# A change to a kernel

A Trainium2 kernel in raw Bass for eight cores. Each change is traced through the code before it is run; then its result is given, and at the end why.

## The inputs

From the reference program:

~~~python
kernel_name = 'mk_flamingo_gated_d2_seqx_r8_c17f87'
~~~

The reference program's inputs, by name, type and shape, before any split over the cores:

~~~text
x: float32 [8, 256, 128]
ctx_1024: float32 [8, 256, 128]
g_xattn: float32 [2]
g_ffn: float32 [2]
L0_ffn_weight: float8_e4m3fn [128, 128]
L0_ffn_weight_scale: float32 []
L0_ffn_bias: float32 [128]
L1_xattn_wq: float32 [128, 128]
L1_xattn_wk: float32 [128, 128]
L1_xattn_wv: float32 [128, 128]
L1_xattn_wo: float32 [128, 128]
L1_xattn_rel_bias: float32 [32, 16]
L1_ffn_wg: float32 [128, 8]
L1_ffn_w1: float32 [8, 128, 128]
L1_ffn_w3: float32 [8, 128, 128]
~~~

## The kernel

This version passes the check below. Parts that the changes do not touch are left out, as marked.

~~~python
import math
from contextlib import ExitStack
import numpy as np
import concourse.bass as bass
from concourse import mybir
CORES = 8
S, D, H = 256, 128, 16
DH = D // H
P = 128
NT = S // P
NE = 8
EPS = 1e-5
NBUCKETS, MAXDIST = 32, 128
FP8_MAX = 448.0
NEG = -1.0e30
HG = 4
NG = H // HG
NP = H // 2
SLOTS = 8
ROWS = SLOTS * DH
Q_HIGH, Q_MID, Q_LOW = slice(0, 3), slice(3, 6, 2), slice(4, 5)
K_HIGH, K_MID, K_LOW = slice(2, 5), slice(1, 6, 4), slice(0, 1)
MAX_SLOT = 6
UNITS0 = 3 * NG
PIECES = 4
W = NT * S - P
DVE_HEADS = (2, 5, 8, 10, 12, 14, 15)
def on_diagonal(n):
    return n % 3 == 0
def unit_heads(n):
    g, k = divmod(n, 3)
    return range(HG * g, HG * g + HG) if k == 0 else range(HG * g + 2 * (k - 1), HG * g + 2 * k)
def last_unit(p):
    return 3 * (p // 2) + 1 + p % 2
def order_of_layer0():
    at = {("table turn",): -9.0, ("table",): -8.5, ("distances",): 0.2, ("write",): 0.25, ("k1",): -4.8, ("k1 out",): -4.7}
    for i in range(PIECES):
        at["K", i] = -8.0 + 0.1 * i
        at["Q", i] = (-5.0, -4.9, 0.5, 3.2)[i]
        at["Q out", i] = (-4.95, 0.5, 2.1, 6.2)[i]
        for k in range(2):
            at["K out", i, k] = (-7.0 + k, -4.9 + 0.05 * k, 0.3 + 0.1 * k, 6.5 + 1.0 * k)[i]
    at["q high", 0], at["q high", 1], at["gates",] = -7.05, -6.4, 2.6
    at["k1 high",], at["v0",], at["k1 rest",], at["k1 middle",], at["k1 low",] = 8.2, 7.0, 12.1, 12.3, 12.6
    for n in range(UNITS0):
        at["first", n] = n
    for p in range(NP):
        at["max", p] = max(last_unit(p) + 3.05, 1.5 * p + 4.05)
        at["stack", p] = at["max", p] - 0.55
        for h in (2 * p, 2 * p + 1):
            at["second", h] = at["max", p] + min(1.05 + 0.5 * p, 2.05) + 0.75 * (h % 2)
            at["mask", h] = at["second", h] + 0.5
    for g in range(NG):
        for kb in range(NT):
            at["values", g, kb] = at["second", HG * g + HG - 1] + LAG[g] + 0.5 * kb
        at["out", g] = at["values", g, 1] + 0.6
    for g in range(NG):
        at["turn", g] = at["second", H - 1] + 0.3 + 0.01 * g if g < EARLY else at["values", NG - 1, 1] + 0.3 + 0.01 * g
    at["heads", 0], at["heads", 1] = at["out", NG - 1] - 0.01, at["out", NG - 1] + 0.5
    for i in range(PIECES):
        at["K1", i] = (17.36, 17.37, 19.1, 19.11)[i]
        for k in range(2):
            at["K1 out", i, k] = 18.4 + 0.1 * i + 0.05 * k
    for i in range(DECODE_STEPS):
        at["decode", i] = UNITS0 + 0.5 * i
    return sorted(at, key=at.get)
def order_of_layer1():
    at = {}
    for i in range(PIECES):
# ... lines 70 to 86 left out
    return sorted(at, key=at.get)
DECODE_STEPS = 9
EARLY = 2
LAG = (4.2, 3.2, 2.2, 1.2)
WARM = 12
PB = 3
DVE_STACKS = (range(NP), ())
DVE_Q = ((0, 1, 3), (0,))
ORDER0, ORDER1 = order_of_layer0(), order_of_layer1()
TOTAL = dict(
    ldx=16, ldn=16, ldt=16, ldrel=16, ldonehot=16, ldgates=32, ldw8=48, ldwk=16, ldwv=16, ldwq=16, ldwo=16,
    ldwg=16, ldw1=16, ldw3=16, distw=16, table=16 * NG, outw=16 * NT,
    rmax=1, tabT=1, tabTt=1, tab=1, distp=1, dist=1, tg=1, half=1, blank=5, filled=10, ident=6, blank1=2, masked=1, warm=1, decode=DECODE_STEPS,
    stats0=5, stats1=5, stats2=5, stats3=5, rstd0=1, rstd1=1, rstd2=1, rstd3=1, xn0=2, d1=2, center=1, wc=6, wcc=7,
    q0hi=2, q0dup=2, q0parts=4, q0low=2, k0hi=1, k0dup=1, k0parts=1, k0mid=1, k0low=1,
    q1hi=2, q1dup=2, q1parts=4, q1low=2, k1hi=1, k1rest=1, k1mid=1, k1low=1,
    K0t=4, K0a=6, K0v=2, Q0t=4, Q0a=1, Q0v=3, K1t=4, K1s=8, Q1t=4, Q1a=3, Q1v=1,
    s0=UNITS0, max0=UNITS0, B0t=NP, B0v=NP, st0=H, exp0=H, pm0=H, av0=NG, ocv0=NG, oT0=NG,
    s1=H, max1=H, B1t=NP, B1a=NP, st1=H, exp1=H, pmp1=H - len(DVE_HEADS), pmv1=len(DVE_HEADS), av1=NG, oc1=2, ocv1=2, oT1=NG,
    v0c=1, k1p=1, k1c=1, v1p=1, v1c=1, rd0=4, at0=4, x1=2, x1b=2, b8g=1,
    scale=5, xsw=1, fp8=8, qz=2, qzT=2, qzc=2, ff=2, x2=2, x2T=2, x2c=2, q1p=2, qs=1, qsa=1,
    rd1=4, at1=4, atT=2, atc=1, atv=1, wo=2, x3=2, x3T=2, x3c=1, x3v=1, lg=1, lgs=1, nm1=1, by_rs=4, above=2, ties=1, rank=1, gexp=2, gk=1,
    gsum=3, h1=4, h3=4, th=4, sil=4, ev=5, dga=8, mix=5, acc=1, part=2, y=2,
)
def gated_two_layer_kernel(nc, x, ctx_n, ctx_t, g_x, g_f, w8, w8s, b8, wq, wk, wv, wo, rel, wg, w1, w3,
                           onehot, out):
    f32, bf16, i32, u8 = mybir.dt.float32, mybir.dt.bfloat16, mybir.dt.int32, mybir.dt.uint8
    ALU, ACT, AX = mybir.AluOpType, mybir.ActivationFunctionType, mybir.AxisListType
    SCALE = 1.0 / math.sqrt(DH)
    dist_d = nc.dram_tensor("bias_by_distance", [H, 2 * S], f32).ap()
    with ExitStack() as ctx:
        def sb(name, shape, dt=f32):
            return ctx.enter_context(nc.sbuf_tensor(name, shape, dt))
        def pb(name):
            return ctx.enter_context(nc.psum_tensor(name, [P, 512], f32))
        sems = {n: ctx.enter_context(nc.semaphore(n)) for n in TOTAL}
        idf, idb = sb("idf", [P, P]), sb("idb", [P, P], bf16)
        causal = sb("causal", [P, HG, P], bf16)
        minus_half, before = sb("minus_half", [P, NT]), sb("before", [P, NE, NE])
# ... lines 126 to 129 left out
        g_s, tg, half = sb("g_s", [P, 4]), sb("tg", [P, 4]), sb("half", [P, 1])
        i1, i2, i3 = (sb(f"code{i}", [D, D], i32) for i in range(3))
        fa, fb, fc = (sb(f"field{i}", [D, D]) for i in range(3))
        relT, rmax, tabT, tab = sb("relT", [H, NBUCKETS]), sb("rmax", [H, 1]), sb("tabT", [H, NBUCKETS]), sb("tab", [NBUCKETS, H])
        onehot_s, dist = sb("onehot_s", [NBUCKETS, 2 * S]), sb("dist", [H, 2 * S])
# ... lines 135 to 140 left out
        d1, center = sb("d1", [P, NT, D]), sb("center", [P, P])
        x1, x1b, x2, x3, b8g = sb("x1", [P, NT, D]), sb("x1b", [P, NT, D]), sb("x2", [P, NT, D]), sb("x3", [P, NT, D]), sb("b8g", [P, D])
        qx, kx = ([sb(f"{n}x{i}", [P, NT * H, SLOTS, DH], bf16) for i in range(2)] for n in "qk")
        rq, rk = ([sb(f"r{n}{i}", [P, NT * H, DH]) for i in range(2)] for n in "qk")
        k1f = sb("k1f", [P, NT, D])
        qA, qB = ([sb(f"{n}{i}", [P, NP, S], bf16) for i in range(2)] for n in ("qA", "qB"))
        kS = [sb(f"kS{i}", [P, H, S], bf16) for i in range(2)]
        vals = [sb(f"vals{i}", [P, NT, H, DH + 1]) for i in range(2)]
        probs = [sb("probs0", [P, PB, HG, S + P]), sb("probs1", [P, PB, HG, NT * S])]
        o = [sb(f"o{i}", [P, NG, S]) for i in range(2)]
        rd, at = [sb(f"rd{i}", [P, NT, H]) for i in range(2)], [sb(f"at{i}", [P, NT, D]) for i in range(2)]
        amax, xs, inv, xsw = (sb(n, [P, NT]) for n in ("amax", "xs", "inv", "xsw"))
        yq, mg, qz = sb("yq", [P, NT, D]), sb("mg", [P, NT, D]), sb("qz", [P, NT, D], bf16)
# ... lines 154 to 160 left out
        pS, pE, pO, pX = ([pb(f"p{n}{i}") for i in range(2)] for n in "SEOX")
        half_bf = {id(t): t[:, :].bitcast(bf16) for t in pS + pE + pO + pX}
        pS.append(pX[1])
        scratch, blank = sb("scratch", [P, NT]), sb("blank", [P, 512], bf16)
        block = ctx.enter_context(nc.Block())
        def by_head(t):
            return t[:, :, :].rearrange("p c (h e) -> p (c h) e", e=DH)
        def slots(t, which):
            return t[:, :, which, :]
        HALF = NT * H // 2
        def query_row(c, h):
            return h // (H // 2) * HALF + c * (H // 2) + h % (H // 2)
        def key_row(c, h):
            return c * H + h
        def half_of(t, i):
            return t[:, :, i * D // 2:(i + 1) * D // 2].rearrange("p c (h e) -> p c h e", e=DH)
        def half_slots(t, i, which):
            return t[:, i * HALF:(i + 1) * HALF, which, :]
        def out_copied(layer, g):
            if layer == 0:
                return "ocv0", g + 1
            return ("oc1", g + 1) if g < 2 else ("ocv1", g - 1)
        def repeated(t, n):
            return t.unsqueeze(2).to_broadcast([P, t.shape[1], n, DH])
        def piece(t, i):
            return t[:, 2 * i:2 * i + 2, :].rearrange("p a s -> p (a s)")
        def queries_bank(layer, i):
            return (((pS[0], ("S", 0)), (pX[0], "X0"), (pE[0], ("E", 0)), (pO[0], ("O", 0))),
                    ((pE[0], ("E", 0)), (pE[1], ("E", 1)), (pX[0], "X0"), (pE[0], ("E", 0))))[layer][i]
        def keys_bank(i):
            return ((pE[0], ("E", 0)), (pE[1], ("E", 1)), (pO[0], ("O", 0)), (pO[1], ("O", 1)))[i]
        def queries_copied(layer, i):
            by_dve = i in DVE_Q[layer]
            return f"Q{layer}v" if by_dve else f"Q{layer}a", sum((j in DVE_Q[layer]) == by_dve for j in range(i + 1))
        def keys_copied(i):
            return "K0v" if i == 1 else "K0a", (2, 2, 4, 6)[i]
        def maxima_copied(layer, p):
            by_dve = p in DVE_STACKS[layer]
            return f"B{layer}v" if by_dve else f"B{layer}a", sum((j in DVE_STACKS[layer]) == by_dve for j in range(p + 1))
        def product_banks(t):
            return ((pX[0], "X0"), (pX[1], "X1")) if t == 2 else ((pS[t % 2], ("S", t % 2)), (pE[t % 2], ("E", t % 2))) if t < 2 else \
                ((pS[0], ("S", 0)), (pE[0], ("E", 0)))
        def queries_turned(layer, i):
            return half_bf[id(queries_bank(layer, i)[0])][:, 0:2 * S]
        def keys_turned(bank, k):
            return half_bf[id(bank)][rows_of(k), 0:2 * S].rearrange("p (a s) -> p a s", a=2)
        def rows_of(k):
            return slice(ROWS * k, ROWS * (k + 1))
        def key_piece(layer, i, k):
            return kS[layer][rows_of(k), 4 * i + k:4 * i + 4:2, :]
        def other_rows(layer, k):
            return kS[layer][rows_of(1 - k), k::2, :].bitcast(f32)
        def bias_of(h):
            a = ebias[:, h, 0:S]
            return bass.AP(a.tensor, a.offset, [a.ap[0], [P, NT], [1, S]])
        @block.sync
        def _(sp):
            def load(dst, src, sem):
                sp.dma_start(dst, src).then_inc(sems[sem], 16)
            load(x_s[:, :, :], x.rearrange("(c p) d -> p c d", p=P), "ldx")
            load(relT[:, :], rel, "ldrel")
# ... lines 222 to 235 left out
            sp.wait_ge(sems["dist"], TOTAL["dist"])
# ... lines 237 to 246 left out
        def _(act):
            def copy(dst, src, sem):
                nc.scalar.activation(dst, src, ACT.Copy).then_inc(sems[sem], 1)
            act.dma_start(ctxn[:, :, :], ctx_n.rearrange("(c p) d -> p c d", p=P)).then_inc(sems["ldn"], 16)
            act.wait_ge(sems["filled"], 1)
            nc.scalar.activation(scratch[:, :], minus_half[:, :], ACT.Exp).then_inc(sems["warm"], 1)
            def exponentials(layer, h):
                g, j = divmod(h, HG)
                if j == 0 and g >= PB:
                    act.wait_ge(sems[f"av{layer}"], g - PB + 1)
                act.wait_ge(sems[f"st{layer}"], h + 1)
                n = NT * S if layer else S + P
                nc.scalar.activation(probs[layer][:, g % PB, j, :], pE[h % 2][:, 0:n], ACT.Exp,
                                     scale=1.0 if layer else SCALE).then_inc(sems[f"exp{layer}"], 1)
            def query_copies(layer, i):
                act.wait_ge(sems[f"q{layer}hi"], i + 1)
                copy(half_slots(qx[layer], i, slice(1, 3)), repeated(half_slots(qx[layer], i, 0), 2), f"q{layer}dup")
            def common(layer, item):
                kind, i = item[0], item[1] if len(item) > 1 else None
                if kind == "Q out" and i not in DVE_Q[layer]:
                    act.wait_ge(sems[f"Q{layer}t"], i + 1)
                    copy(piece(qA[layer], i), queries_turned(layer, i), f"Q{layer}a")
                elif kind == "stack" and i not in DVE_STACKS[layer]:
                    act.wait_ge(sems[f"B{layer}t"], i + 1)
                    copy(qB[layer][:, i, :], half_bf[id(pX[0])][:, 0:S], f"B{layer}a")
                elif kind == "second":
                    exponentials(layer, i)
                elif kind == "out" and layer and i < 2:
                    act.wait_ge(sems[f"av{layer}"], i + 1)
                    copy(o[layer][:, i, :], pO[i % 2][:, 0:S], f"oc{layer}")
# ... lines 277 to 279 left out
            copy(slots(kx[0], K_MID), repeated(rk[0][:, :, :], 2), "k0mid")
            act.wait_ge(sems["rmax"], TOTAL["rmax"])
            nc.scalar.activation(tabT[:, :], relT[:, :], ACT.Exp, bias=rmax[:, 0:1]).then_inc(sems["tabT"], 1)
            for item in ORDER0:
                common(0, item)
                if item[0] == "K out" and item[1] != 1:
                    act.wait_ge(sems["K0t"], item[1] + 1)
                    copy(key_piece(0, *item[1:]), keys_turned(keys_bank(item[1])[0], item[2]), "K0a")
                elif item[0] == "q high":
                    query_copies(0, item[1])
                elif item[0] == "k1 out":
                    act.wait_ge(sems["k1p"], 1)
                    copy(k1f[:, :, :].rearrange("p c d -> p (c d)"), pS[1][:, 0:S], "k1c")
                elif item[0] == "k1 high":
# ... lines 294 to 296 left out
                elif item[0] == "gates":
                    act.wait_ge(sems["ldgates"], TOTAL["ldgates"])
                    nc.scalar.activation(tg[:, :], g_s[:, :], ACT.Tanh).then_inc(sems["tg"], 1)
                elif item[0] == "table":
                    act.wait_ge(sems["tabTt"], TOTAL["tabTt"])
                    copy(tab[:, :], pS[1][0:NBUCKETS, 0:H], "tab")
                elif item[0] == "write":
                    act.wait_ge(sems["distp"], TOTAL["distp"])
                    copy(dist[:, :], pX[1][0:H, :], "dist")
                elif item[0] == "K1 out":
                    i, k = item[1:]
                    act.wait_ge(sems["K1t"], i + 1)
                    if i == 0:
                        act.wait_ge(sems["blank1"], TOTAL["blank1"])
                    copy(key_piece(1, i, k), keys_turned((pS + pE)[i if i < 2 else i + 1], k), "K1s")
            act.wait_ge(sems["wc"], 2)
            copy(wqc[:, :], pS[0][:, 0:D], "wcc")
            copy(wgc[:, :], pS[0][:, D:D + NE], "wcc")
            for i, (w, bank) in enumerate(((w1c, pS[1]), (w1c, pE[0]), (w3c, pE[1]), (w3c, pS[0]))):
                act.wait_ge(sems["wc"], 3 + i)
                copy(w[:, i % 2 * 4 * D:(i % 2 + 1) * 4 * D], bank[:, :], "wcc")
            act.wait_ge(sems["ldwo"], TOTAL["ldwo"])
            nc.scalar.activation(wog[:, :], wo_s[:, :], ACT.Copy, scale=tg[:, 1:2]).then_inc(sems["wcc"], 1)
            act.wait_ge(sems["v1p"], 1)
            copy(vals[1][:, :, :, 0:DH], pE[0][:, 0:S].rearrange("p (c h e) -> p c h e", c=NT, h=H), "v1c")
# ... lines 322 to 328 left out
            act.wait_ge(sems["q1p"], 2)
            nc.scalar.activation(xn[2][:, 1, :], pS[1][:, 0:D], ACT.Copy, scale=rs[2][:, 1:2]).then_inc(sems["qsa"], 1)
            for i in range(2):
                query_copies(1, i)
# ... lines 333 to 338 left out
            def half_tanh(t):
                act.wait_ge(sems["h1"], t + 1)
                if t >= 2:
                    act.wait_ge(sems["sil"], t - 1)
                nc.scalar.activation(th[:, t % 2, :], product_banks(t)[0][0][:, :], ACT.Tanh, scale=rh[:, t // 2:t // 2 + 1]).then_inc(sems["th"], 1)
            def diagonals(t):
                for j in range(4):
                    e = 4 * (t % 2) + j
                    nc.scalar.activation(diag[:, t - 2, j, :], idf[:, :], ACT.Copy, scale=gk[:, 1, e:e + 1]).then_inc(sems["dga"], 1)
# ... lines 348 to 360 left out
        def _(pool):
            def fill(ins):
                ins.then_inc(sems["filled"], 1)
            fill(pool.memset(minus_half[:, :], -0.5))
            fill(pool.memset(blank[:, :], 0.0))
            for t in (idb, idf):
                pool.memset(t[:, :], 1.0).then_inc(sems["ident"], 1)
            pool.wait_ge(sems["ident"], 2)
            for t in (idb, idf):
                pool.affine_select(out=t[:, :], in_=t[:, :], compare_op=ALU.is_ge, fill=0.0, base=0,
                                   pattern=[[1, P]], channel_multiplier=-1).then_inc(sems["ident"], 1)
            pool.wait_ge(sems["ident"], 4)
            for t in (idb, idf):
                pool.affine_select(out=t[:, :], in_=t[:, :], compare_op=ALU.is_ge, fill=0.0, base=0,
                                   pattern=[[-1, P]], channel_multiplier=1).then_inc(sems["ident"], 1)
            pool.wait_ge(sems["blank"], 1)
            fill(pool.memset(kx[0][:, :, MAX_SLOT, 0:1], 1.0))
            pool.wait_ge(sems["filled"], 3)
            fill(pool.memset(other_rows(0, 1), 0.0))
            pool.wait_ge(sems["filled"], 4)
            def root(i):
                pool.wait_ge(sems[f"stats{i}"], TOTAL[f"stats{i}"])
                r = rs[i] if i < 3 else rh
                pool.tensor_tensor(r[:, :], r[:, :], minus_half[:, :], ALU.pow).then_inc(sems[f"rstd{i}"], 1)
            root(0)
            pool.wait_ge(sems["k0mid"], 1)
            pool.tensor_tensor(kx[0][:, :, K_LOW.start, :], rk[0][:, :, :], kx[0][:, :, K_MID.start, :],
                               ALU.subtract).then_inc(sems["k0low"], 1)
            fill(pool.memset(causal[:, :, :], 0.0))
            pool.wait_ge(sems["filled"], 5)
            fill(pool.affine_select(out=causal[:, :, :], in_=causal[:, :, :], compare_op=ALU.is_ge, fill=NEG, base=0,
                                    pattern=[[0, HG], [-1, P]], channel_multiplier=1))
            for t in vals:
                fill(pool.memset(t[:, :, :, DH:DH + 1], 1.0))
            pool.wait_ge(sems["blank"], 3)
            fill(pool.memset(kx[1][:, :, MAX_SLOT, 0:1], 1.0))
            fill(pool.memset(before[:, :, :], 1.0))
            pool.wait_ge(sems["filled"], TOTAL["filled"])
            pool.affine_select(out=before[:, :, :], in_=before[:, :, :], compare_op=ALU.is_gt, fill=0.0, base=0,
                               pattern=[[1, NE], [-1, NE]], channel_multiplier=0).then_inc(sems["masked"], 1)
            for ready, k in (("masked", 0), ("blank1", 1)):
                pool.wait_ge(sems[ready], 1)
                pool.memset(other_rows(1, k), 0.0).then_inc(sems["blank1"], 1)
            pool.wait_ge(sems["blank1"], TOTAL["blank1"])
            for item in ORDER0:
                if item[0] == "mask":
                    h = item[1]
                    pool.wait_ge(sems["exp0"], h + 1)
                    pu = probs[0][:, h // HG % PB, h % HG, :].rearrange("p (b t) -> p b t", t=P)[:, 0:3:2, :]
                    pool.affine_select(out=pu, in_=pu, compare_op=ALU.is_ge, fill=0.0, base=0,
                                       pattern=[[0, NT], [1, P]], channel_multiplier=-1).then_inc(sems["pm0"], 1)
            pool.tensor_scalar(center[:, :], idf[:, :], 1.0 / D, None, ALU.subtract).then_inc(sems["center"], 1)
            pool.wait_ge(sems["tg"], TOTAL["tg"])
            pool.wait_ge(sems["ldw8"], TOTAL["ldw8"])
            pool.tensor_scalar(b8g[:, :], b8_s[:, :], tg[:, 2:3], None, ALU.mult).then_inc(sems["b8g"], 1)
            root(1)
            pool.wait_ge(sems["b8g"], TOTAL["b8g"])
# ... lines 418 to 427 left out
            pool.wait_ge(sems["half"], TOTAL["half"])
# ... lines 429 to 433 left out
            pool.tensor_tensor(nmr[:, :], nm1[:, :], rs[3][:, :], ALU.mult).then_inc(sems["by_rs"], 1)
            pool.tensor_scalar(rsq[:, :], rs[3][:, :], half[:, 0:1], None, ALU.mult).then_inc(sems["by_rs"], 1)
            pool.wait_ge(sems["by_rs"], 3)
            pool.tensor_tensor(rsq[:, :], rsq[:, :], rs[3][:, :], ALU.mult).then_inc(sems["by_rs"], 1)
# ... lines 438 to 448 left out
        def _(dve):
            v = nc.vector
            def raised(ins, sem):
                ins.then_inc(sems[sem], 1)
            for t in (kx[0], qx[0], kx[1], qx[1]):
                raised(v.memset(t[:, :, MAX_SLOT:, :].rearrange("p n s e -> p n (s e)").bitcast(f32), 0.0), "blank")
            raised(v.memset(other_rows(0, 0), 0.0), "blank")
            def stats(i, src, ready):
                for c in range(NT):
                    if ready:
                        dve.wait_ge(sems[ready], c + 1)
                    v.bn_stats(bn[i][:, c, :], src[:, c, :]).then_inc(sems[f"stats{i}"], 1)
                for c in range(NT):
                    dve.wait_ge(sems[f"stats{i}"], c + 1)
                    v.bn_aggr(mv[i][:, c, :], bn[i][:, c, :]).then_inc(sems[f"stats{i}"], 1)
                dve.wait_ge(sems[f"stats{i}"], 2 * NT)
                if i < 3:
                    v.tensor_scalar(rs[i][:, :], mv[i][:, :, 1], EPS, None, ALU.add).then_inc(sems[f"stats{i}"], 1)
                else:
                    v.tensor_scalar(rh[:, :], mv[i][:, :, 1], EPS, 4.0, ALU.add, ALU.mult).then_inc(sems[f"stats{i}"], 1)
            def normalise(i, src):
                dve.wait_ge(sems[f"rstd{i}"], TOTAL[f"rstd{i}"])
                for c in range(NT):
                    v.tensor_scalar(xn[i][:, c, :], src[:, c, :], mv[i][:, c, 0:1], rs[i][:, c:c + 1],
                                    ALU.subtract, ALU.mult).then_inc(sems[f"xn{i}"], 1)
            def split_queries(layer, src):
                q, t, r = f"q{layer}", qx[layer], rq[layer]
                def slot(i, which):
                    return half_slots(t, i, which).rearrange("p (c h) e -> p c h e", c=NT)
                def rests(i):
                    return r[:, i * HALF:(i + 1) * HALF, :]
                def high(i):
                    v.tensor_copy(slot(i, 0), half_of(src, i)).then_inc(sems[q + "hi"], 1)
                def rest(i):
                    dve.wait_ge(sems[q + "hi"], i + 1)
                    v.tensor_tensor(rests(i).rearrange("p (c h) e -> p c h e", c=NT), half_of(src, i), slot(i, 0),
                                    ALU.subtract).then_inc(sems[q + "parts"], 1)
                def middle(i):
                    dve.wait_ge(sems[q + "parts"], 2 * i + 1)
                    v.tensor_copy(half_slots(t, i, Q_MID), repeated(rests(i), 2)).then_inc(sems[q + "parts"], 1)
                def low(i):
                    dve.wait_ge(sems[q + "parts"], 2 * i + 2)
                    v.tensor_tensor(half_slots(t, i, Q_LOW.start), rests(i), half_slots(t, i, Q_MID.start),
                                    ALU.subtract).then_inc(sems[q + "low"], 1)
# ... lines 493 to 507 left out
            v.tensor_reduce(rmax[:, :], relT[:, :], AX.X, ALU.max, negate=True).then_inc(sems["rmax"], 1)
# ... lines 509 to 515 left out
                    dve.wait_ge(sems["decode"], step)
# ... lines 517 to 528 left out
            def stack_piece(layer, i):
                dve.wait_ge(sems[f"Q{layer}t"], i + 1)
                v.tensor_copy(piece(qA[layer], i), queries_turned(layer, i)).then_inc(sems[f"Q{layer}v"], 1)
            def stack_maxima(layer, p):
                dve.wait_ge(sems[f"B{layer}t"], p + 1)
                v.tensor_copy(qB[layer][:, p, :], half_bf[id(pX[0])][:, 0:S]).then_inc(sems[f"B{layer}v"], 1)
            def maxima(layer, n):
                dve.wait_ge(sems[f"s{layer}"], n + 1)
                slot = qx[layer][:, :, MAX_SLOT, 0]
                if layer:
                    dst, width = slot[:, query_row(0, n):query_row(1, n) + 1:H // 2], S
                else:
                    c, hs = 0 if on_diagonal(n) else 1, unit_heads(n)
                    dst, width = slot[:, query_row(c, hs.start):query_row(c, hs.start) + len(hs)], P if on_diagonal(n) else S
                v.tensor_reduce(dst, pS[n % 3][:, :].rearrange("p (n k) -> p n k", k=width), AX.X, ALU.max,
                                negate=True).then_inc(sems[f"max{layer}"], 1)
            def out_copy(layer, g):
                dve.wait_ge(sems[f"av{layer}"], g + 1)
                v.tensor_copy(o[layer][:, g, :], pO[g % 2][:, 0:S]).then_inc(sems[f"ocv{layer}"], 1)
            def heads_out(layer, last):
                hs = slice(HG * EARLY, H) if last else slice(0, HG * EARLY)
                n = hs.stop - hs.start
                dve.wait_ge(sems[f"oT{layer}"], NG if last else EARLY)
                ot = [pX[c][:, :].rearrange("p (h r) -> p h r", h=H)[:, hs, :] for c in range(NT)]
                for c in range(NT):
                    v.reciprocal(rd[layer][:, c, hs], ot[c][:, :, DH]).then_inc(sems[f"rd{layer}"], 1)
                for c in range(NT):
                    dve.wait_ge(sems[f"rd{layer}"], c + 1 + (NT if last else 0))
                    v.tensor_tensor(at[layer][:, c, :].rearrange("p (h e) -> p h e", h=H)[:, hs, :], ot[c][:, :, 0:DH],
                                    rd[layer][:, c, hs].unsqueeze(2).to_broadcast([P, n, DH]), ALU.mult).then_inc(sems[f"at{layer}"], 1)
            for item in ORDER0:
                if item[0] == "Q out" and item[1] in DVE_Q[0]:
                    stack_piece(0, item[1])
                elif item[0] == "K out" and item[1] == 1:
                    dve.wait_ge(sems["K0t"], item[1] + 1)
                    v.tensor_copy(key_piece(0, *item[1:]), keys_turned(keys_bank(item[1])[0], item[2])).then_inc(sems["K0v"], 1)
                elif item[0] == "first":
                    maxima(0, item[1])
                elif item[0] == "stack" and item[1] in DVE_STACKS[0]:
                    stack_maxima(0, item[1])
                elif item[0] == "k1 rest":
                    dve.wait_ge(sems["k1hi"], 1)
# ... lines 571 to 584 left out
            dve.wait_ge(sems["tg"], TOTAL["tg"])
            raised(v.tensor_scalar(half[:, :], tg[:, 3:4], 0.5, None, ALU.mult), "half")
# ... lines 587 to 666 left out
            dve.wait_ge(sems["masked"], TOTAL["masked"])
# ... lines 668 to 673 left out
            def silu(t):
                dve.wait_ge(sems["th"], t + 1)
                v.scalar_tensor_tensor(out=sil[:, t % 2, :], in0=th[:, t % 2, :], scalar=1.0, in1=product_banks(t)[0][0][:, :],
                                       op0=ALU.add, op1=ALU.mult).then_inc(sems["sil"], 1)
            def experts(t, cols=slice(0, 4 * D)):
                dve.wait_ge(sems["sil"], t + 1)
                dve.wait_ge(sems["h3"], t + 1)
                v.tensor_tensor(ev[:, t, :, :].rearrange("p e d -> p (e d)")[:, cols], sil[:, t % 2, cols], product_banks(t)[1][0][:, cols],
                                ALU.mult).then_inc(sems["ev"], 1)
# ... lines 683 to 714 left out
        def _(pe):
            mm, tr = nc.tensor.matmul, nc.tensor.transpose
            read_by = {}
            def take(bank, sem=None, k=None):
                if bank in read_by:
                    reader, count = read_by[bank]
                    pe.wait_ge(sems[reader], count)
                read_by[bank] = (sem, k)
            def turn_piece(bank, src, row, i, sem):
                dst = half_bf[id(bank)]
                for a in range(2):
                    for c in range(NT):
                        n = row(c, 2 * (2 * i + a))
                        last = tr(dst[:, a * S + c * P:a * S + (c + 1) * P], src[:, n:n + 2, :, :].rearrange("p h s e -> p (h s e)"), idb[:, :])
                last.then_inc(sems[sem], 1)
            def turn_queries(layer, i):
                if i % 2 == 0:
                    pe.wait_ge(sems[f"q{layer}dup"], i // 2 + 1)
                    pe.wait_ge(sems[f"q{layer}low"], i // 2 + 1)
                bank, name = queries_bank(layer, i)
                take(name, *queries_copied(layer, i))
                turn_piece(bank, qx[layer], query_row, i, f"Q{layer}t")
            def operands(layer, stack, h):
                return stack[layer][:, h // 2, :], kS[layer][:, h, :]
            def first_pass(layer, n):
                dst = pS[n % 3]
                take("X1" if n % 3 == 2 else ("S", n % 3), f"max{layer}", n + 1)
                if layer == 0 and n == 0:
                    pe.wait_ge(sems["filled"], 6)
                if layer == 0 and n % 3 == 0:
                    copied, k = keys_copied(n // 3)
                    pe.wait_ge(sems[copied], k)
                    copied, k = queries_copied(0, n // 3)
                    pe.wait_ge(sems[copied], k)
                if layer and n % HG == 0:
                    copied, k = queries_copied(1, n // HG)
                    pe.wait_ge(sems[copied], k)
                if layer:
                    q, k = operands(1, qA, n)
                    for c in range(NT):
                        last = mm(dst[:, c * S:(c + 1) * S], q[:, c * P:(c + 1) * P], k, start=True, stop=True)
                elif on_diagonal(n):
                    mm(dst[:, :], idb[:, :], causal[:, :, :].rearrange("p h k -> p (h k)"), start=True, stop=False, skip_group_check=True)
                    for j, h in enumerate(unit_heads(n)):
                        q, k = operands(0, qA, h)
                        last = mm(dst[:, j * P:(j + 1) * P], q[:, 0:P], k[:, 0:P], start=False, stop=(j == HG - 1), skip_group_check=True)
                else:
                    diagonal = dst[:, :].rearrange("p (h k) -> p h k", k=S)[:, :, P:S]
                    mm(diagonal, idb[:, :], causal[:, 0:2, :], start=True, stop=False, skip_group_check=True)
                    for j, h in enumerate(unit_heads(n)):
                        q, k = operands(0, qA, h)
                        last = mm(dst[:, j * S:(j + 1) * S], q[:, P:S], k, start=False, stop=(j == 1), skip_group_check=True)
                last.then_inc(sems[f"s{layer}"], 1)
            def turn_maxima(layer, p):
                take("X0", *maxima_copied(layer, p))
                pe.wait_ge(sems[f"max{layer}"], 2 * p + 2 if layer else last_unit(p) + 1)
                dst = half_bf[id(pX[0])]
                for c in range(NT):
                    n = query_row(c, 2 * p)
                    last = tr(dst[:, c * P:(c + 1) * P], qx[layer][:, n:n + 2, :, :].rearrange("p h s e -> p (h s e)"), idb[:, :])
                last.then_inc(sems[f"B{layer}t"], 1)
            def second_pass(layer, h):
                dst = pE[h % 2]
                take(("E", h % 2), f"exp{layer}", h + 1)
                copied, k = maxima_copied(layer, h // 2)
                pe.wait_ge(sems[copied], k)
                q, k = operands(layer, qB, h)
                mm(dst[:, 0:S], k[:, 0:P], q, start=True, stop=True)
                if layer:
                    last = mm(dst[:, S:2 * S], k[:, P:S], q, start=True, stop=True)
                else:
                    last = mm(dst[:, S:S + P], k[:, P:S], q[:, P:S], start=True, stop=True)
                last.then_inc(sems[f"st{layer}"], 1)
# ... lines 788 to 791 left out
                        pe.wait_ge(sems["filled"], TOTAL["filled"])
# ... lines 793 to 812 left out
            def turn_heads(layer, g):
                copied, k = out_copied(layer, g)
                pe.wait_ge(sems[copied], k)
                if g in (0, EARLY):
                    for c in range(NT):
                        take(f"X{c}", f"at{layer}", NT if g == 0 else NT + c + 1)
                for c in range(NT):
                    last = tr(pX[c][:, g * P:(g + 1) * P], o[layer][:, g, c * P:(c + 1) * P], idf[:, :])
                last.then_inc(sems[f"oT{layer}"], 1)
            def turn(dst, src, ident_, ready, sem):
                for c in range(NT):
                    pe.wait_ge(sems[ready], c + 1)
                    last = tr(dst[:, c * P:(c + 1) * P], src[:, c, :], ident_)
                last.then_inc(sems[sem], 1)
            def by_token(dst, lhs, w, sem):
                for c in range(NT):
                    last = mm(dst[:, c * D:(c + 1) * D], lhs[:, c * P:(c + 1) * P], w[:, :], start=True, stop=True)
                last.then_inc(sems[sem], 1)
            def common(layer, item):
                kind, i = item[0], item[1] if len(item) > 1 else None
                if kind == "Q":
                    turn_queries(layer, i)
                elif kind == "first":
                    first_pass(layer, i)
                elif kind == "max":
                    turn_maxima(layer, i)
                elif kind == "second":
                    second_pass(layer, i)
                elif kind == "values":
                    values(layer, i, item[2])
                elif kind == "turn":
                    turn_heads(layer, i)
            pe.wait_ge(sems["filled"], 2)
            for i in range(WARM):
                mm(pS[i % 2][:, :], blank[:, 0:P], blank[:, :], start=True, stop=True)
            pe.wait_ge(sems["ident"], TOTAL["ident"])
            for item in ORDER0:
                if item[0] == "K":
                    if item[1] == 0:
                        pe.wait_ge(sems["blank"], TOTAL["blank"])
                        pe.wait_ge(sems["filled"], 4)
                        pe.wait_ge(sems["k0dup"], 1)
                        pe.wait_ge(sems["k0low"], 1)
                    bank, name = keys_bank(item[1])
                    take(name, *keys_copied(item[1]))
                    turn_piece(bank, kx[0], key_row, item[1], "K0t")
                elif item[0] == "k1":
# ... lines 860 to 863 left out
                elif item[0] == "table turn":
                    take(("S", 1), "tab", 1)
                    pe.wait_ge(sems["tabT"], TOTAL["tabT"])
                    tr(pS[1][0:NBUCKETS, 0:H], tabT[:, :], idf[0:H, 0:H]).then_inc(sems["tabTt"], 1)
                elif item[0] == "K1":
                    i = item[1]
                    if i == 0:
                        pe.wait_ge(sems["k1low"], TOTAL["k1low"])
                    take(("S", i) if i < 2 else ("E", i - 2), "K1s", 2 * (i + 1))
                    turn_piece((pS + pE)[i if i < 2 else i + 1], kx[1], key_row, i, "K1t")
                elif item[0] == "distances":
                    take("X1", "dist", 1)
                    pe.wait_ge(sems["ldonehot"], TOTAL["ldonehot"])
                    mm(pX[1][0:H, :], tab[:, :], onehot_s[:, :], start=True, stop=True).then_inc(sems["distp"], 1)
                else:
                    common(0, item)
            pe.wait_ge(sems["center"], TOTAL["center"])
            pe.wait_ge(sems["ldwq"], TOTAL["ldwq"])
            take(("S", 0), "wcc", 2)
            mm(pS[0][:, 0:D], center[:, :], wq_s[:, :], start=True, stop=True).then_inc(sems["wc"], 1)
            pe.wait_ge(sems["ldwg"], TOTAL["ldwg"])
            mm(pS[0][:, D:D + NE], center[:, :], wg_s[:, :], start=True, stop=True).then_inc(sems["wc"], 1)
            pe.wait_ge(sems["ldw1"], TOTAL["ldw1"])
            pe.wait_ge(sems["ldw3"], TOTAL["ldw3"])
            for i, (w, bank, name) in enumerate(((w1_s, pS[1], ("S", 1)), (w1_s, pE[0], ("E", 0)), (w3_s, pE[1], ("E", 1)), (w3_s, pS[0], ("S", 0)))):
                take(name, "wcc", 3 + i)
                mm(bank[:, :], center[:, :], w[:, i % 2 * 4:i % 2 * 4 + 4, :].rearrange("p e d -> p (e d)"), start=True, stop=True).then_inc(sems["wc"], 1)
            pe.wait_ge(sems["ldwv"], TOTAL["ldwv"])
            take(("E", 0), "v1c", 1)
# ... lines 893 to 897 left out
            pe.wait_ge(sems["decode"], TOTAL["decode"])
# ... lines 899 to 910 left out
            pe.wait_ge(sems["K1s"], TOTAL["K1s"])
# ... lines 912 to 933 left out
            def expert_products(t):
                c, cols = t // 2, slice(t % 2 * 4 * D, (t % 2 + 1) * 4 * D)
                for (bank, name), w, sem, freed in zip(product_banks(t), (w1c, w3c), ("h1", "h3"), ("sil", "ev")):
                    take(name, freed, t + 1)
                    mm(bank[:, :], x3T[:, c * P:(c + 1) * P], w[:, cols], start=True, stop=True).then_inc(sems[sem], 1)
            def expert_sum(t):
                pe.wait_ge(sems["dga"], 4 * (t - 1))
                for j in range(4):
                    if j % 2 == 0:
                        pe.wait_ge(sems["ev"], t + 1 + (j // 2 if t == 3 else 0))
                    last = mm(pO[1][:, 0:D], diag[:, t - 2, j, :], ev[:, t, j, :], start=(t == 2 and j == 0), stop=(t == 3 and j == 3))
                if t == 3:
                    last.then_inc(sems["acc"], 1)
# ... lines 947 to 951 left out
def kernel(**inputs):
# ... lines 953 to 977 left out
    args = [nc.dram_tensor(n, per_core[0][n].shape, _mybir.dt.from_np(per_core[0][n].dtype), kind="ExternalInput").ap()
            for n in arguments]
    args.append(nc.dram_tensor("out", (S, D), _mybir.dt.float32, kind="ExternalOutput").ap())
# ... lines 981 to 984 left out
~~~

## The check

Each version is built for the chip and then run in the instruction-level simulator with its race detector on. The run must end, and the outputs must be finite and agree with the reference within bounds. A version can fail by a data race, a semaphore race, a deadlock, NaN or inf, wrong values, a read of memory that it has not written, or a refusal by the build. The simulator fills memory that was never written with NaN and refuses most reads of bytes that still belong to an earlier tile.

## Change 1, to the kernel above

~~~diff
--- before.py
+++ after.py
@@ -26,29 +26,31 @@
 W = NT * S - P
 DVE_HEADS = (2, 5, 8, 10, 12, 14, 15)
 def on_diagonal(n):
-    return n % 3 == 0
+    return n % 6 in (2, 3)
 def unit_heads(n):
-    g, k = divmod(n, 3)
-    return range(HG * g, HG * g + HG) if k == 0 else range(HG * g + 2 * (k - 1), HG * g + 2 * k)
+    half, k = divmod(n, 6)
+    if k in (2, 3):
+        return range(2 * HG * half + k - 2, 2 * HG * (half + 1), 2)
+    first = HG * (2 * half + k // 4) + k % 2
+    return range(first, first + 3, 2)
 def last_unit(p):
-    return 3 * (p // 2) + 1 + p % 2
+    return 6 * (p // 4) + (3, 5)[p // 2 % 2]
 def order_of_layer0():
     at = {("table turn",): -9.0, ("table",): -8.5, ("distances",): 0.2, ("write",): 0.25, ("k1",): -4.8, ("k1 out",): -4.7}
     for i in range(PIECES):
         at["K", i] = -8.0 + 0.1 * i
         at["Q", i] = (-5.0, -4.9, 0.5, 3.2)[i]
         at["Q out", i] = (-4.95, 0.5, 2.1, 6.2)[i]
-        for k in range(2):
-            at["K out", i, k] = (-7.0 + k, -4.9 + 0.05 * k, 0.3 + 0.1 * k, 6.5 + 1.0 * k)[i]
+        at["K out", i] = (-7.0, -4.9, 0.3, 6.5)[i]
     at["q high", 0], at["q high", 1], at["gates",] = -7.05, -6.4, 2.6
     at["k1 high",], at["v0",], at["k1 rest",], at["k1 middle",], at["k1 low",] = 8.2, 7.0, 12.1, 12.3, 12.6
     for n in range(UNITS0):
         at["first", n] = n
     for p in range(NP):
-        at["max", p] = max(last_unit(p) + 3.05, 1.5 * p + 4.05)
+        at["max", p] = (6.05, 7.2, 8.4, 9.6, 12.05, 12.9, 14.05, 15.0)[p]
         at["stack", p] = at["max", p] - 0.55
         for h in (2 * p, 2 * p + 1):
-            at["second", h] = at["max", p] + min(1.05 + 0.5 * p, 2.05) + 0.75 * (h % 2)
+            at["second", h] = at["max", p] + min(1.05 + 0.5 * p, 2.05) + 0.6 * (h % 2)
             at["mask", h] = at["second", h] + 0.5
     for g in range(NG):
         for kb in range(NT):
@@ -59,8 +61,7 @@
     at["heads", 0], at["heads", 1] = at["out", NG - 1] - 0.01, at["out", NG - 1] + 0.5
     for i in range(PIECES):
         at["K1", i] = (17.36, 17.37, 19.1, 19.11)[i]
-        for k in range(2):
-            at["K1 out", i, k] = 18.4 + 0.1 * i + 0.05 * k
+        at["K1 out", i] = 18.4 + 0.1 * i
     for i in range(DECODE_STEPS):
         at["decode", i] = UNITS0 + 0.5 * i
     return sorted(at, key=at.get)
@@ -96,11 +97,11 @@
 TOTAL = dict(
     ldx=16, ldn=16, ldt=16, ldrel=16, ldonehot=16, ldgates=32, ldw8=48, ldwk=16, ldwv=16, ldwq=16, ldwo=16,
     ldwg=16, ldw1=16, ldw3=16, distw=16, table=16 * NG, outw=16 * NT,
-    rmax=1, tabT=1, tabTt=1, tab=1, distp=1, dist=1, tg=1, half=1, blank=5, filled=10, ident=6, blank1=2, masked=1, warm=1, decode=DECODE_STEPS,
+    rmax=1, tabT=1, tabTt=1, tab=1, distp=1, dist=1, tg=1, half=1, blank=4, filled=9, ident=6, masked=1, warm=1, decode=DECODE_STEPS,
     stats0=5, stats1=5, stats2=5, stats3=5, rstd0=1, rstd1=1, rstd2=1, rstd3=1, xn0=2, d1=2, center=1, wc=6, wcc=7,
     q0hi=2, q0dup=2, q0parts=4, q0low=2, k0hi=1, k0dup=1, k0parts=1, k0mid=1, k0low=1,
     q1hi=2, q1dup=2, q1parts=4, q1low=2, k1hi=1, k1rest=1, k1mid=1, k1low=1,
-    K0t=4, K0a=6, K0v=2, Q0t=4, Q0a=1, Q0v=3, K1t=4, K1s=8, Q1t=4, Q1a=3, Q1v=1,
+    K0t=4, K0a=3, K0v=1, Q0t=4, Q0a=1, Q0v=3, K1t=4, K1s=4, Q1t=4, Q1a=3, Q1v=1,
     s0=UNITS0, max0=UNITS0, B0t=NP, B0v=NP, st0=H, exp0=H, pm0=H, av0=NG, ocv0=NG, oT0=NG,
     s1=H, max1=H, B1t=NP, B1a=NP, st1=H, exp1=H, pmp1=H - len(DVE_HEADS), pmv1=len(DVE_HEADS), av1=NG, oc1=2, ocv1=2, oT1=NG,
     v0c=1, k1p=1, k1c=1, v1p=1, v1c=1, rd0=4, at0=4, x1=2, x1b=2, b8g=1,
@@ -144,7 +145,7 @@
         rq, rk = ([sb(f"r{n}{i}", [P, NT * H, DH]) for i in range(2)] for n in "qk")
         k1f = sb("k1f", [P, NT, D])
         qA, qB = ([sb(f"{n}{i}", [P, NP, S], bf16) for i in range(2)] for n in ("qA", "qB"))
-        kS = [sb(f"kS{i}", [P, H, S], bf16) for i in range(2)]
+        kS = [sb(f"kS{i}", [P, NP, S], bf16) for i in range(2)]
         vals = [sb(f"vals{i}", [P, NT, H, DH + 1]) for i in range(2)]
         probs = [sb("probs0", [P, PB, HG, S + P]), sb("probs1", [P, PB, HG, NT * S])]
         o = [sb(f"o{i}", [P, NG, S]) for i in range(2)]
@@ -193,7 +194,7 @@
             by_dve = i in DVE_Q[layer]
             return f"Q{layer}v" if by_dve else f"Q{layer}a", sum((j in DVE_Q[layer]) == by_dve for j in range(i + 1))
         def keys_copied(i):
-            return "K0v" if i == 1 else "K0a", (2, 2, 4, 6)[i]
+            return "K0v" if i == 1 else "K0a", (1, 1, 2, 3)[i]
         def maxima_copied(layer, p):
             by_dve = p in DVE_STACKS[layer]
             return f"B{layer}v" if by_dve else f"B{layer}a", sum((j in DVE_STACKS[layer]) == by_dve for j in range(p + 1))
@@ -202,14 +203,10 @@
                 ((pS[0], ("S", 0)), (pE[0], ("E", 0)))
         def queries_turned(layer, i):
             return half_bf[id(queries_bank(layer, i)[0])][:, 0:2 * S]
-        def keys_turned(bank, k):
-            return half_bf[id(bank)][rows_of(k), 0:2 * S].rearrange("p (a s) -> p a s", a=2)
+        def keys_turned(bank):
+            return half_bf[id(bank)][:, 0:2 * S]
         def rows_of(k):
             return slice(ROWS * k, ROWS * (k + 1))
-        def key_piece(layer, i, k):
-            return kS[layer][rows_of(k), 4 * i + k:4 * i + 4:2, :]
-        def other_rows(layer, k):
-            return kS[layer][rows_of(1 - k), k::2, :].bitcast(f32)
         def bias_of(h):
             a = ebias[:, h, 0:S]
             return bass.AP(a.tensor, a.offset, [a.ap[0], [P, NT], [1, S]])
@@ -284,7 +281,7 @@
                 common(0, item)
                 if item[0] == "K out" and item[1] != 1:
                     act.wait_ge(sems["K0t"], item[1] + 1)
-                    copy(key_piece(0, *item[1:]), keys_turned(keys_bank(item[1])[0], item[2]), "K0a")
+                    copy(piece(kS[0], item[1]), keys_turned(keys_bank(item[1])[0]), "K0a")
                 elif item[0] == "q high":
                     query_copies(0, item[1])
                 elif item[0] == "k1 out":
@@ -304,11 +301,9 @@
                     act.wait_ge(sems["distp"], TOTAL["distp"])
                     copy(dist[:, :], pX[1][0:H, :], "dist")
                 elif item[0] == "K1 out":
-                    i, k = item[1:]
+                    i = item[1]
                     act.wait_ge(sems["K1t"], i + 1)
-                    if i == 0:
-                        act.wait_ge(sems["blank1"], TOTAL["blank1"])
-                    copy(key_piece(1, i, k), keys_turned((pS + pE)[i if i < 2 else i + 1], k), "K1s")
+                    copy(piece(kS[1], i), keys_turned((pS + pE)[i if i < 2 else i + 1]), "K1s")
             act.wait_ge(sems["wc"], 2)
             copy(wqc[:, :], pS[0][:, 0:D], "wcc")
             copy(wgc[:, :], pS[0][:, D:D + NE], "wcc")
@@ -375,9 +370,6 @@
                                    pattern=[[-1, P]], channel_multiplier=1).then_inc(sems["ident"], 1)
             pool.wait_ge(sems["blank"], 1)
             fill(pool.memset(kx[0][:, :, MAX_SLOT, 0:1], 1.0))
-            pool.wait_ge(sems["filled"], 3)
-            fill(pool.memset(other_rows(0, 1), 0.0))
-            pool.wait_ge(sems["filled"], 4)
             def root(i):
                 pool.wait_ge(sems[f"stats{i}"], TOTAL[f"stats{i}"])
                 r = rs[i] if i < 3 else rh
@@ -387,7 +379,7 @@
             pool.tensor_tensor(kx[0][:, :, K_LOW.start, :], rk[0][:, :, :], kx[0][:, :, K_MID.start, :],
                                ALU.subtract).then_inc(sems["k0low"], 1)
             fill(pool.memset(causal[:, :, :], 0.0))
-            pool.wait_ge(sems["filled"], 5)
+            pool.wait_ge(sems["filled"], 4)
             fill(pool.affine_select(out=causal[:, :, :], in_=causal[:, :, :], compare_op=ALU.is_ge, fill=NEG, base=0,
                                     pattern=[[0, HG], [-1, P]], channel_multiplier=1))
             for t in vals:
@@ -398,10 +390,6 @@
             pool.wait_ge(sems["filled"], TOTAL["filled"])
             pool.affine_select(out=before[:, :, :], in_=before[:, :, :], compare_op=ALU.is_gt, fill=0.0, base=0,
                                pattern=[[1, NE], [-1, NE]], channel_multiplier=0).then_inc(sems["masked"], 1)
-            for ready, k in (("masked", 0), ("blank1", 1)):
-                pool.wait_ge(sems[ready], 1)
-                pool.memset(other_rows(1, k), 0.0).then_inc(sems["blank1"], 1)
-            pool.wait_ge(sems["blank1"], TOTAL["blank1"])
             for item in ORDER0:
                 if item[0] == "mask":
                     h = item[1]
@@ -452,7 +440,6 @@
                 ins.then_inc(sems[sem], 1)
             for t in (kx[0], qx[0], kx[1], qx[1]):
                 raised(v.memset(t[:, :, MAX_SLOT:, :].rearrange("p n s e -> p n (s e)").bitcast(f32), 0.0), "blank")
-            raised(v.memset(other_rows(0, 0), 0.0), "blank")
             def stats(i, src, ready):
                 for c in range(NT):
                     if ready:
@@ -539,7 +526,7 @@
                     dst, width = slot[:, query_row(0, n):query_row(1, n) + 1:H // 2], S
                 else:
                     c, hs = 0 if on_diagonal(n) else 1, unit_heads(n)
-                    dst, width = slot[:, query_row(c, hs.start):query_row(c, hs.start) + len(hs)], P if on_diagonal(n) else S
+                    dst, width = slot[:, query_row(c, hs.start):query_row(c, hs[-1]) + 1:2], P if on_diagonal(n) else S
                 v.tensor_reduce(dst, pS[n % 3][:, :].rearrange("p (n k) -> p n k", k=width), AX.X, ALU.max,
                                 negate=True).then_inc(sems[f"max{layer}"], 1)
             def out_copy(layer, g):
@@ -561,7 +548,7 @@
                     stack_piece(0, item[1])
                 elif item[0] == "K out" and item[1] == 1:
                     dve.wait_ge(sems["K0t"], item[1] + 1)
-                    v.tensor_copy(key_piece(0, *item[1:]), keys_turned(keys_bank(item[1])[0], item[2])).then_inc(sems["K0v"], 1)
+                    v.tensor_copy(piece(kS[0], item[1]), keys_turned(keys_bank(item[1])[0])).then_inc(sems["K0v"], 1)
                 elif item[0] == "first":
                     maxima(0, item[1])
                 elif item[0] == "stack" and item[1] in DVE_STACKS[0]:
@@ -735,16 +722,17 @@
                 take(name, *queries_copied(layer, i))
                 turn_piece(bank, qx[layer], query_row, i, f"Q{layer}t")
             def operands(layer, stack, h):
-                return stack[layer][:, h // 2, :], kS[layer][:, h, :]
+                return stack[layer][rows_of(h % 2), h // 2, :], kS[layer][rows_of(h % 2), h // 2, :]
             def first_pass(layer, n):
                 dst = pS[n % 3]
                 take("X1" if n % 3 == 2 else ("S", n % 3), f"max{layer}", n + 1)
                 if layer == 0 and n == 0:
-                    pe.wait_ge(sems["filled"], 6)
-                if layer == 0 and n % 3 == 0:
-                    copied, k = keys_copied(n // 3)
+                    pe.wait_ge(sems["filled"], 5)
+                if layer == 0 and n % 6 in (0, 2):
+                    i = 2 * (n // 6) + n % 6 // 2
+                    copied, k = keys_copied(i)
                     pe.wait_ge(sems[copied], k)
-                    copied, k = queries_copied(0, n // 3)
+                    copied, k = queries_copied(0, i)
                     pe.wait_ge(sems[copied], k)
                 if layer and n % HG == 0:
                     copied, k = queries_copied(1, n // HG)
@@ -850,7 +838,7 @@
                 if item[0] == "K":
                     if item[1] == 0:
                         pe.wait_ge(sems["blank"], TOTAL["blank"])
-                        pe.wait_ge(sems["filled"], 4)
+                        pe.wait_ge(sems["filled"], 3)
                         pe.wait_ge(sems["k0dup"], 1)
                         pe.wait_ge(sems["k0low"], 1)
                     bank, name = keys_bank(item[1])
@@ -869,7 +857,7 @@
                     i = item[1]
                     if i == 0:
                         pe.wait_ge(sems["k1low"], TOTAL["k1low"])
-                    take(("S", i) if i < 2 else ("E", i - 2), "K1s", 2 * (i + 1))
+                    take(("S", i) if i < 2 else ("E", i - 2), "K1s", i + 1)
                     turn_piece((pS + pE)[i if i < 2 else i + 1], kx[1], key_row, i, "K1t")
                 elif item[0] == "distances":
                     take("X1", "dist", 1)
~~~

### Trace

1. Hunks in order.
 - `on_diagonal`, `unit_heads`, `last_unit`: regroup the 12 layer-0 units by head parity.
 - `order_of_layer0`: one `K out` and one `K1 out` per piece; new `max` and `second` times.
 - `TOTAL`: blank 4, filled 9, blank1 gone, K0a 3, K0v 1, K1s 4.
 - `kS`: [P, NP, S] instead of [P, H, S].
 - `keys_copied`, `keys_turned`; `key_piece` and `other_rows` removed.
 - ACT key copies: whole 128-row pieces; the `blank1` wait goes.
 - Pool: three `other_rows` memsets and their waits go; the causal wait becomes 4.
 - DVE: one memset goes; `maxima` output steps by 2; key copy by piece.
 - PE: `operands` take 64 rows; `first_pass` waits, `filled` thresholds and the K1 `take` count change.

2. Units by hand. n=0: heads 0,2; n=1: 1,3; n=2: 0,2,4,6 (diagonal); n=3: 1,3,5,7; n=4: `first`=4, heads 4,6; n=5: 5,7. n=6..11 repeat this for heads 8..15. Each head gets one diagonal and one off-diagonal unit. `last_unit`: p=0,1 gives 3; p=2,3 gives 5; p=4,5 gives 9; p=6,7 gives 11. Heads 4..7 end in unit 5, so the maxima waits of 4, 6, 10 and 12 cover all needed units.

3. `maxima` output. `query_row(c,h) = h//8*16 + c*8 + h%8`. Unit 3: rows 1..7 step 2, four rows, and 512/128=4 sources. Unit 10 (c=1, heads 12,14): rows 28 and 30, two rows, and 512/256=2. Shapes agree and source order is head order. Could a write overlap a row that `turn_maxima` reads? For p=0 the rows are 0,1,8,9, read after max0>=4; later units 4,5 write rows 12..15, and the second half writes rows 16 and up. Even as whole spans these miss.

4. Does a query turn read `MAX_SLOT` after a maximum is written there? PE issues Q1 at -4.9, Q2 at 0.5 and Q3 at 3.2. Unit 2 is the first to write any of heads 4..7, after `s0`>=3; unit 6 is the first for heads 8 up. The Trainium skill's TensorE page has matmuls complete in program order, so those increments cover the earlier turns.

5. Key layout. `turn_piece` puts the even head in rows 0..63 and the odd in 64..127, with columns a*256+c*128. `piece(kS[0], i)` is [:, 2i:2i+2, :] flattened to 512 columns; `keys_turned` is [:, 0:512] of a bf16 view. Head h is found at `rows_of(h % 2), h // 2`, the same halves as in `qA` and `qB`. The old zeroed other half is no longer contracted, so no unwritten or nonzero row enters. Both operands start at partition 0 or 64, which are legal row tiles.

6. Do two row tiles now meet in one PSUM bank? The Trainium skill's PSUM page says that writes from different row tiles of one mode into one bank × quadrant collide. Within a unit all heads share parity, so only one 64-row tile follows the mask. The mask matmul `idb` is a full-height 128-row matmul: its row groups include those of the tile that follows, so it is not another tile running beside it, and matmuls complete in order. Units 2 (even) and 5 (odd) both use pX[1], but `take("X1", "max0", n + 1)` makes unit 5 wait for max0>=3. `second_pass` uses pE[h % 2], so each bank keeps one parity, and reuse also waits on exp. Layer 1 has one head per bank, with the same `take`. This closes.

7. Accumulation: unit 0's mask has start=True on columns 128..255 and 384..511; heads with start=False overwrite the cleared columns and add onto the mask. Diagonal units mask all 512 columns. Unchanged in effect.

8. Key and query waits. n=0,2,6,8 give i=0,1,2,3. Keys: K0a 1, K0v 1, K0a 2, K0a 3; ACT copies pieces 0,2,3 in that order, DVE piece 1. Queries: Q0v 1, Q0v 2, Q0a 1, Q0v 3. Unit 2 is first to need piece 1, unit 8 first to need piece 3. `take` in Q3 on O0 waits K0a 2, copied by ACT at 0.3. K1: counts 1..4 for pieces 0..3, total 4, with banks S0, S1, E0, E1 on both sides.

9. `filled`: minus_half 1, blank 2, kx0 ones 3, causal memset 4, causal select 5, vals 6 and 7, kx1 8, before 9. The waits 2, 3, 4, 5 and 9 each name the intended write. `blank` has four memsets. No printed wait on `blank1` remains.

10. Removed Pool waits. `root(0)` reads `minus_half`, formerly behind filled>=4. What orders it now? Pool still waits ident>=2 and >=4, whose increments come from later Pool instructions. The Trainium skill's GPSIMD page says a core starts N+1 after finishing its share of N, and completion needs all eight cores; so a later instruction's count implies the earlier memset has landed. That page's stale-read warning concerns a different core's partitions with no wait; here a wait stands between. ACT's filled>=1 wait likewise rests on Pool increments arriving in order. `center` reads idf after exp0, which follows PE's ident 6.

11. Deadlock in the new order. DVE `stack 0` (5.5) waits for PE `max 0` (6.05); PE before it needs max0>=4, which DVE gave in first 3. `stack 1` (6.65) needs `max 1` (7.2): PE passes first 7 (max0>=5) and second 0 (B0v 1), both served. `stack 4` (11.5) needs 12.05: PE needs first 11 (max0>=9) and second 4..6 (B0v 4), served. `stack 6` (13.5) needs 14.05: values 0 wants masks of heads 0..3. `stack 7` (14.45) needs 15.0: second 8..10 use stacks 4,5.

12. Second times run 7.1, 7.7, 8.75, 9.35, ... 14.1, 14.7, 14.95, 15.55, 16.1, 16.7, 17.05, 17.65, monotone in h, so the exp0 counts hold. exp of head 12 (16.1) waits av0>=1; values 0 ends near 14.05. K1 out 0 (18.4) follows K1 (17.36) and second 15. Turns 2,3 wait for heads 0 and outs at 19.95 as DVE lists them. No cycle appears.

13. Left out: parts of `decode`, `values`, `split_queries` and `order_of_layer1`, and the handling of `v0`.

14. Weighing: no fault was followed to a failure. The riskiest new access is the 64-row matmul pair sharing PSUM banks; parity grouping in `unit_heads` plus `take(...)` closes it. Next is the `minus_half` read, ordered by `pool.wait_ge(sems["ident"], 4)`. The forecast is that the version should pass.

Verdict before the run: it passes the check (chance of passing: 84 in 100).

### Result

The version passed the check. It also gave the right result on a Trainium2 chip.

## Why change 1 passed

A near version failed with a data race:

~~~text
PsumBankConflict: PSUM bank conflict (core 0): PE WRITE(pE1) and the earlier Activation READ(pE1) both use PSUM bank 3, partitions 0-31, and nothing orders them: the earlier instruction is Activation instruction #19 and engine PE is only synchronized with Activation instructions through #18.
Prior Instruction I-117 : ACT Activation wait:S[st0]>=2 out=[dt.float32@probs0_set+384:[[4608, 128], [1, 384]]] in=[dt.float32@pE1_set:[[512, 128], [1, 384]], 0, 0.35355339059327373, 0] func=ActivationFunctionType.Exp  update:S[exp0]++1
[cut]
~~~

From that version to this one:

~~~diff
--- before.py
+++ after.py
@@ -48,8 +48,8 @@
         at["first", n] = n
     for p in range(NP):
-        at["max", p] = max(last_unit(p) + 3.05, 1.5 * p + 4.05)
+        at["max", p] = (6.05, 7.2, 8.4, 9.6, 12.05, 12.9, 14.05, 15.0)[p]
         at["stack", p] = at["max", p] - 0.55
         for h in (2 * p, 2 * p + 1):
-            at["second", h] = at["max", p] + min(1.05 + 0.5 * p, 2.05) + 0.75 * (h % 2)
+            at["second", h] = at["max", p] + min(1.05 + 0.5 * p, 2.05) + 0.6 * (h % 2)
             at["mask", h] = at["second", h] + 0.5
     for g in range(NG):
~~~

The place most easily broken is reuse of a `pE` bank. `second_pass` guards it with `take(("E", h % 2), f"exp{layer}", h + 1)`: a count, which means "head h has been read" only if heads are issued in ascending order. That rule comes from the code.

In the near version the new `last_unit` gives 3 for p=0 and p=1, so the old `max` formula gives 6.05 for both. With the 0.75 term, `second` falls at 7.1, 7.85 for heads 0, 1 and 7.6, 8.35 for heads 2, 3: order 0, 2, 1, 3. ACT follows the same order, so exp0 reaches 2 when head 2 is done. PE's head 3, likely the unnamed write, waits exp0>=2 for pE1 while head 1 may still be reading it. The message agrees: I-117 waits `S[st0]>=2`, writes `probs0_set+384` (head 1) and is Activation #19, while PE is synchronized through #18.

Here the tuple `(6.05, 7.2, 8.4, ...)` puts `second` at 7.1, 7.7, 8.75, 9.35 and keeps all sixteen ascending to 17.65, so each count names its head. The tuple alone would keep them ascending even at 0.75 (not run). The starting kernel had the same `take`; its older `last_unit` gave maxima 4.05 and 5.55, so heads 0 to 3 fell at 5.1, 5.85, 7.1, 7.85.

The trace in hindsight. The forecast was right. Step 12 decided it: it listed the `second` times and concluded "monotone in h, so the exp0 counts hold", which is the property the near version lacked. Step 14 nevertheless named the 64-row pairs as the riskiest access; the near failure was in the issue order. One false detail, in step 12: "wait for heads 0 and outs at 19.95". Only out 3 is at 19.95; heads 0 is at 19.94 and out 2 at 18.85. No cycle follows from it. The chip result shows that the mask matmul followed by a 64-row tile in one bank, argued in step 6 by inference, gave right values in that run. Step 13 left the unprinted lines open.

To carry over. When a change moves list times that sort an issue order, recompute the order of every item whose bank reuse waits on a running count such as exp0>=h+1, and check that the items still come in index order.
